# A change to a kernel

A Trainium2 kernel in Tile for eight cores. Each change is traced through the code before it is run; then its result is given, and at the end why.

## The inputs

From the reference program:

~~~python
kernel_name = 'mk_perceiver_d1_seqx_r2_ba9054'
~~~

The reference program's inputs, by name, type and shape, before any split over the cores:

~~~text
x: bfloat16 [64, 32, 512]
ctx_1024: bfloat16 [64, 257, 512]
mask_Bx1x1xS2_fk0: bfloat16 [64, 1, 1, 257]
L0_xattn_Wq: bfloat16 [512, 512]
L0_xattn_bq: bfloat16 [512]
L0_xattn_Wk: bfloat16 [512, 512]
L0_xattn_bk: bfloat16 [512]
L0_xattn_Wv: bfloat16 [512, 512]
L0_xattn_bv: bfloat16 [512]
L0_xattn_Wo: bfloat16 [512, 512]
L0_xattn_bo: bfloat16 [512]
L0_attn_in_proj_w: bfloat16 [512, 2048]
L0_attn_conv_w: bfloat16 [1024, 1, 4]
L0_attn_conv_b: bfloat16 [1024]
L0_attn_x_proj_w: bfloat16 [1024, 33]
L0_attn_dt_w: bfloat16 [1024]
L0_attn_dt_b: bfloat16 [1024]
L0_attn_A_log: bfloat16 [1024, 16]
L0_attn_D: bfloat16 [1024]
L0_attn_out_proj_w: bfloat16 [1024, 512]
L0_ffn_w1: bfloat16 [2048, 512]
L0_ffn_b1: bfloat16 [2048]
L0_ffn_w2: bfloat16 [512, 2048]
L0_ffn_b2: bfloat16 [512]
~~~

## The kernel

This version passes the check below.

~~~python
import ml_dtypes
import numpy as np
import concourse.bass as bass
import concourse.tile as tile
from concourse import mybir
AF = mybir.ActivationFunctionType
OP = mybir.AluOpType
AX = mybir.AxisListType
BF = mybir.dt.bfloat16
F32 = mybir.dt.float32
PSUM = bass.MemoryType.PSUM
DRAM = bass.MemoryType.DRAM
R = 8
NB = 8
T = 32
D = 512
KEYS = 257
G = 4
E = 1024
N = 16
FT = 16
MAGIC = 12582912.0
EPS_LN = 1e-5
EPS_Q = 1e-8
ALL = ("core_a", "core_b", "hbm")
def input_shard_spec():
    return {
        "x": (ALL, None, None),
        "ctx_1024": (ALL, None, None),
        "mask_Bx1x1xS2_fk0": (ALL, None, None, None),
        "L0_ffn_w1": (ALL, None),
        "L0_ffn_w2": (ALL, None),
    }
def _tables():
    p = np.arange(128)
    t_of, b_of = p // 8, p % 8
    qb = p // 16
    ident = np.eye(128)
    bmask = (b_of[:, None] == qb[None, :]).astype(np.float32)
    tsel = (t_of[:, None] == np.arange(16)[None, :]).astype(np.float32)
    tselx = np.repeat(tsel, 128, axis=1)
    cpos = np.zeros((128, 16, 16, 8))
    for t in range(16):
        cpos[:, t, t, :] = (qb[:, None] == np.arange(8)[None, :])
    a = np.concatenate([ident, bmask, tsel], axis=1)
    b = np.concatenate([tselx, cpos.reshape(128, 2048)], axis=1)
    return a.astype(ml_dtypes.bfloat16), b.astype(ml_dtypes.bfloat16)
def kernel(tc, ins, outs):
    nc = tc.nc
    PE, V, S, P, SY = nc.tensor, nc.vector, nc.scalar, nc.gpsimd, nc.sync
    out = outs[0]
    tab_a_np, tab_b_np = _tables()
    tab_a = nc.inline_tensor(tab_a_np, name="tab_a")
    tab_b = nc.inline_tensor(tab_b_np, name="tab_b")
    groups = [list(range(R))]
    cst = tc.tile_pool(name="cst", bufs=1)
    dr = tc.tile_pool(name="dr", bufs=1, space=DRAM)
    with cst as c, dr as dp:
        ta = c.tile([128, 272], BF, name="ta")
        ident, bmask, tsel = ta[:, 0:128], ta[:, 128:256], ta[:, 256:272]
        identf = c.tile([128, 128], F32, name="identf")
        onesf = c.tile([128, 128], F32, name="onesf")
        onesb = c.tile([1, 128], BF, name="onesb")
        x_sb = c.tile([128, 2, D], BF, name="x_sb")
        x2 = c.tile([128, 2, D], F32, name="x2")
        x3 = c.tile([128, 2, D], F32, name="x3")
        eps_t = c.tile([128, 2], F32, name="eps_t")
        wg = c.tile([128, R, 2048], BF, name="wg")
        wsg = c.tile([128, R, 66], F32, name="wsg")
        wsmine = c.tile([128, 66], F32, name="wsmine")
        mxs = c.tile([128, 8], F32, name="mxs")
        mxg = c.tile([128, R, 1], F32, name="mxg")
        mxg2 = c.tile([128, R, 1], F32, name="mxg2")
        res = c.tile([128, 2, D], BF, name="res")
        resg0 = c.tile([128, R, D], BF, name="resg0")
        resg1 = c.tile([128, R, D], BF, name="resg1")
        win = c.tile([128, 4, 2 * E], BF, name="win")
        wout = c.tile([128, 8, D], BF, name="wout")
        wxp = c.tile([128, 8, 33], BF, name="wxp")
        cw = c.tile([128, 8, 4], BF, name="cw")
        cwf = c.tile([128, 8, 4], F32, name="cwf")
        cb = c.tile([8, 128], BF, name="cb")
        cbT = c.tile([128, 8], F32, name="cbT")
        cdiag = c.tile([128, 8, 4, 128], BF, name="cdiag")
        dtw = c.tile([128, E], BF, name="dtw")
        dtb = c.tile([128, E], BF, name="dtb")
        Dbc = c.tile([128, E], BF, name="Dbc")
        Abc = c.tile([128, E], BF, name="Abc")
        al = c.tile([128, 8, N], BF, name="al")
        V.memset(onesf[:], 1.0)
        V.memset(onesb[:], 1.0)
        V.memset(eps_t[:, 0:1], EPS_LN)
        V.memset(eps_t[:, 1:2], -0.5)
        SY.dma_start(out=ta[:], in_=tab_a[:, :])
        SY.dma_start(out=x_sb[:], in_=ins["x"][:, :, :].rearrange("b (a t) d -> t b a d", a=2))
        with tc.collective(
            replica_groups=groups,
            shared_outs=[wg[:], wsg[:], mxg[:], mxg2[:], resg0[:], resg1[:]],
            sems=5,
        ) as cc:
            sem_w, sem_m1, sem_m2, sem_r0, sem_r1 = cc.sems
            def layernorm(pool, src, stats, dst, ai):
                V.bn_stats(stats[:, 0:6], src)
                V.bn_aggr(stats[:, 6:8], stats[:, 0:6])
                P.tensor_tensor(stats[:, 7:8], stats[:, 7:8], eps_t[:, 0:1], OP.add)
                P.tensor_tensor(stats[:, 7:8], stats[:, 7:8], eps_t[:, 1:2], OP.pow)
                V.tensor_scalar(dst, src, stats[:, 6:7], stats[:, 7:8], OP.subtract, OP.mult)
            with (
                tc.tile_pool(name="att", bufs=1) as at,
                tc.tile_pool(name="attw", bufs=2) as aw,
                tc.tile_pool(name="attc", bufs=4) as ac,
                tc.tile_pool(name="atr", bufs=2, space=PSUM) as p_tr,
                tc.tile_pool(name="amm", bufs=2, space=PSUM) as p_mm,
                tc.tile_pool(name="as", bufs=3, space=PSUM) as p_s,
                tc.tile_pool(name="apv", bufs=1, space=PSUM) as p_pv,
            ):
                ctxl = at.tile([8, D], BF, name="ctxl")
                wmine = at.tile([128, 2048], BF, name="wmine")
                KTl = at.tile([128, G, NB], BF, name="KTl")
                ctxTl = at.tile([128, 4, NB], BF, name="ctxTl")
                wq = at.tile([128, 4, D], BF, name="wq", tag="e4")
                wk = at.tile([128, 4, D], BF, name="wk")
                wv = at.tile([128, 4, D], BF, name="wv")
                wo = at.tile([128, 4, D], BF, name="wo")
                bo = at.tile([1, D], BF, name="bo")
                bqkv = at.tile([12, 128], BF, name="bqkv")
                bT = at.tile([128, 12], F32, name="bT")
                Vl = at.tile([8, D], BF, name="Vl")
                Vlms = [at.tile([4, 2, G, 128], BF, name=f"Vlm{i}") for i in range(2)]
                mk = at.tile([128, NB, KEYS], BF, name="mk")
                xn = at.tile([128, 2, D], BF, name="xn", tag="e2")
                xnT = at.tile([128, 4, 256], BF, name="xnT")
                Qb = at.tile([128, NB, G, 4, T], BF, name="Qb")
                OT = at.tile([128, G, 256], BF, name="OT")
                ws = at.tile([128, 12], F32, name="ws")
                dg = at.tile([64, 64], F32, name="dg")
                w_in = lambda k: ins[k][:, :].rearrange("(k p) m -> p k m", p=128)
                c_in = ins["ctx_1024"]
                ctx = {}
                def load_ctx(b):
                    ctx[b] = ac.tile([128, 2, D], BF, name="ctx")
                    (SY if b % 2 else S).dma_start(
                        out=ctx[b][:], in_=c_in[b, 0:256, :].rearrange("(k p) d -> p k d", p=128))
                load_ctx(0)
                load_ctx(1)
                SY.dma_start(out=wq[:], in_=w_in("L0_xattn_Wq"))
                S.dma_start(out=wk[:], in_=w_in("L0_xattn_Wk"))
                SY.dma_start(out=ctxl[:], in_=c_in[:, 256, :])
                S.dma_start(out=wv[:], in_=w_in("L0_xattn_Wv"))
                load_ctx(2)
                load_ctx(3)
                for i, nm in enumerate(("bq", "bk", "bv")):
                    SY.dma_start(out=bqkv[4 * i:4 * i + 4, :],
                                 in_=ins["L0_xattn_" + nm][:].rearrange("(g p) -> g p", p=128))
                SY.dma_start(out=mk[:], in_=ins["mask_Bx1x1xS2_fk0"][:, 0, 0, :].partition_broadcast(128))
                SY.dma_start(out=wo[:], in_=w_in("L0_xattn_Wo"))
                SY.dma_start(out=bo[:], in_=ins["L0_xattn_bo"][None, :])
                SY.dma_start(out=win[:], in_=ins["L0_attn_in_proj_w"][:, :].rearrange("(k p) m -> p k m", p=128))
                S.dma_start(out=wout[:], in_=ins["L0_attn_out_proj_w"][:, :].rearrange("(k p) m -> p k m", p=128))
                SY.dma_start(out=wxp[:], in_=ins["L0_attn_x_proj_w"][:, :].rearrange("(k p) m -> p k m", p=128))
                SY.dma_start(out=cw[:], in_=ins["L0_attn_conv_w"][:, 0, :].rearrange("(k p) m -> p k m", p=128))
                SY.dma_start(out=cb[:], in_=ins["L0_attn_conv_b"][:].rearrange("(k p) -> k p", p=128))
                SY.dma_start(out=al[:], in_=ins["L0_attn_A_log"][:, :].rearrange("(k p) m -> p k m", p=128))
                S.dma_start(out=dtw[:], in_=ins["L0_attn_dt_w"][:].partition_broadcast(128))
                S.dma_start(out=dtb[:], in_=ins["L0_attn_dt_b"][:].partition_broadcast(128))
                S.dma_start(out=Dbc[:], in_=ins["L0_attn_D"][:].partition_broadcast(128))
                P.memset(Qb[:], 0.0)
                for v_ in Vlms:
                    P.memset(v_[:], 0.0)
                V.tensor_copy(identf[:], ident)
                ptb = p_tr.tile([128, 1024], BF, name="tr")
                PE.transpose(ptb[:, 0:12], bqkv[:], ident[0:12, 0:12])
                V.tensor_copy(bT[:], ptb[:, 0:12])
                st = at.tile([128, 2, 8], F32, name="st")
                for a in range(2):
                    layernorm(at, x_sb[:, a], st[:, a], xn[:, a], a)
                pt = p_tr.tile([128, 1024], BF, name="tr")
                for a in range(2):
                    for k in range(4):
                        PE.transpose(pt[:, k * 256 + a * 128:k * 256 + a * 128 + 128],
                                     xn[:, a, k * 128:(k + 1) * 128], ident)
                V.tensor_copy(xnT[:].rearrange("p k t -> p (k t)"), pt[:])
                V.tensor_scalar(bT[:, 0:4], bT[:, 0:4], float(1.0 / np.sqrt(32.0)), None, OP.mult)
                for g in range(G):
                    pq = p_mm.tile([128, 512], F32, name="mm")
                    for k in range(4):
                        PE.matmul(pq[:, 0:256], wq[:, k, g * 128:(g + 1) * 128], xnT[:, k, :],
                                  start=(k == 0), stop=(k == 3))
                    for h in range(4):
                        s = slice(32 * h, 32 * h + 32)
                        o = Qb[s, :, g, h, :]
                        i = pq[s, 0:256].rearrange("p (t b) -> p b t", b=NB)
                        if h % 2:
                            V.tensor_scalar(o, i, float(1.0 / np.sqrt(32.0)), bT[s, g:g + 1], OP.mult, OP.add)
                        else:
                            S.activation(o, i, AF.Identity, bias=bT[s, g:g + 1], scale=float(1.0 / np.sqrt(32.0)))
                pl = p_tr.tile([128, 1024], BF, name="tr")
                for k in range(4):
                    PE.transpose(pl[:, k * 8:k * 8 + 8], ctxl[:, k * 128:(k + 1) * 128], ident[0:8, 0:8])
                V.tensor_copy(ctxTl[:].rearrange("p k b -> p (k b)"), pl[:, 0:32])
                pk = p_mm.tile([128, 512], F32, name="mm")
                for g in range(G):
                    for k in range(4):
                        PE.matmul(pk[:, g * 8:g * 8 + 8], wk[:, k, g * 128:(g + 1) * 128], ctxTl[:, k, :],
                                  start=(k == 0), stop=(k == 3))
                V.tensor_tensor(KTl[:], pk[:, 0:32].rearrange("p (g b) -> p g b", g=G),
                                bT[:, 4:8].unsqueeze(2).to_broadcast([128, G, NB]), OP.add)
                pv = p_mm.tile([128, 512], F32, name="mm")
                for k in range(4):
                    PE.matmul(pv[0:8, :], ctxTl[:, k, :], wv[:, k, :], start=(k == 0), stop=(k == 3))
                V.tensor_copy(Vl[:], pv[0:8, :])
                w1n = at.tile([128, 2, D], BF, name="w1n", tag="e2")
                w2n = at.tile([64, 2048], BF, name="w2n", tag="e4")
                SY.dma_start(out=w1n[:], in_=ins["L0_ffn_w1"][:, :].rearrange("(j p) d -> p j d", p=128))
                SY.dma_start(out=w2n[:], in_=ins["L0_ffn_w2"][:, :])
                def weights_quant():
                    V.tensor_reduce(ws[:, 0:2], w1n[:], AX.X, OP.max, apply_absolute_value=True)
                    V.tensor_reduce(ws[0:64, 2:3], w2n[:], AX.X, OP.max, apply_absolute_value=True)
                    V.memset(ws[64:128, 2:3], 1.0)
                    V.tensor_scalar(ws[:, 3:6], ws[:, 0:3], EPS_Q, float(1.0 / 127.0), OP.max, OP.mult)
                    V.reciprocal(ws[:, 6:9], ws[:, 3:6])
                    V.tensor_copy(wsmine[:, 0:2], ws[:, 3:5])
                    w1f = at.tile([128, 2, D], F32, name="w1f", tag="wf")
                    w1i = at.tile([128, 2, D], BF, name="w1i", tag="wi")
                    for j in range(2):
                        P.tensor_scalar(w1f[:, j], w1n[:, j], ws[:, 6 + j:7 + j], MAGIC, OP.mult, OP.add)
                    P.tensor_scalar(w1f[:], w1f[:], MAGIC + 127.0, MAGIC - 128.0, OP.min, OP.max)
                    P.tensor_scalar(w1i[:], w1f[:], -MAGIC, 1.0, OP.add, OP.mult)
                    p1 = p_tr.tile([128, 1024], BF, name="tr")
                    for j in range(2):
                        for k in range(4):
                            PE.transpose(p1[:, k * 256 + j * 128:k * 256 + j * 128 + 128],
                                         w1i[:, j, k * 128:(k + 1) * 128], ident)
                    V.tensor_copy(wmine[:, 0:1024], p1[:])
                    w2i = at.tile([64, 2048], BF, name="w2i", tag="wi")
                    for j in range(2):
                        s = slice(1024 * j, 1024 * j + 1024)
                        w2f = at.tile([64, 1024], F32, name="w2f", tag="wf")
                        P.tensor_scalar(w2f[:], w2n[:, s], ws[0:64, 8:9], MAGIC, OP.mult, OP.add)
                        P.tensor_scalar(w2f[:], w2f[:], MAGIC + 127.0, MAGIC - 128.0, OP.min, OP.max)
                        P.tensor_scalar(w2i[:, s], w2f[:], -MAGIC, 1.0, OP.add, OP.mult)
                    p2 = p_tr.tile([128, 1024], BF, name="tr")
                    for f in range(FT):
                        PE.transpose(p2[:, f * 64:(f + 1) * 64], w2i[:, f * 128:(f + 1) * 128], ident[0:64, 0:64])
                    V.tensor_copy(wmine[:, 1024:2048], p2[:])
                    V.tensor_scalar(dg[:], identf[0:64, 0:64], ws[0:64, 5:6], None, OP.mult)
                    p3 = p_mm.tile([128, 512], F32, name="mm")
                    PE.matmul(p3[:, 0:64], onesf[0:64, :], dg[:], start=True, stop=True)
                    V.tensor_copy(wsmine[:, 2:66], p3[:, 0:64])
                    inc = cc.remote_dma_broadcast_einops(wg[:], wmine[:], remote_sem=sem_w, repeat="R p f -> S p R f")
                    inc += cc.remote_dma_broadcast_einops(wsg[:], wsmine[:], remote_sem=sem_w, repeat="R p f -> S p R f")
                    cc.wait_inc(sem_w, inc, acquire=[wg[:], wsg[:]])
                def mamba_params():
                    pt = p_tr.tile([128, 1024], BF, name="tr")
                    PE.transpose(pt[:, 0:8], cb[:], ident[0:8, 0:8])
                    V.tensor_copy(cbT[:], pt[:, 0:8])
                    P.tensor_copy(cwf[:], cw[:])
                    for e in range(8):
                        for k in range(4):
                            P.tensor_scalar(cdiag[:, e, k, :], ident, cwf[:, e, k:k + 1], 1.0, OP.mult, OP.mult)
                    alr = at.tile([128, 8, NB, N], BF, name="alr")
                    P.tensor_copy(alr[:], al[:].unsqueeze(2).to_broadcast([128, 8, NB, N]))
                    pt = p_tr.tile([128, 1024], BF, name="tr")
                    for e in range(8):
                        PE.transpose(pt[:, e * 128:(e + 1) * 128], alr[:, e].rearrange("p b n -> p (b n)"), ident)
                    S.activation(Abc[:], pt[:], AF.Exp)
                def attend(b, KT, VV):
                    mkf = aw.tile([128, KEYS], F32, name="mkf")
                    P.tensor_scalar(mkf[:], mk[:, b, :], -1.0e9, 1.0, OP.mult, OP.mult)
                    pt0 = p_tr.tile([128, 1024], BF, name="tr")
                    ptl = p_tr.tile([128, 1024], BF, name="tr")
                    Pb = aw.tile([128, G, KEYS], BF, name="Pb")
                    sm = aw.tile([128, 12], F32, name="sm")
                    for g in range(G):
                        ps = p_s.tile([128, 512], F32, name="s")
                        PE.matmul(ps[:, 0:KEYS], Qb[:, b, g].rearrange("p h t -> p (h t)"), KT[:, g, b % 2, :],
                                  start=True, stop=True)
                        ns = aw.tile([128, KEYS], F32, name="ns")
                        V.tensor_tensor_reduce(ns[:], ps[:, 0:KEYS], mkf[:], -1.0, 3.0e38, OP.add, OP.min,
                                               sm[:, g:g + 1])
                        S.activation(Pb[:, g, :], ns[:], AF.Exp, bias=sm[:, g:g + 1], scale=-1.0,
                                     accum_out=sm[:, 4 + g:5 + g])
                        V.reciprocal(sm[:, 8 + g:9 + g], sm[:, 4 + g:5 + g])
                        P.tensor_scalar(Pb[:, g, :], Pb[:, g, :], sm[:, 8 + g:9 + g], 1.0, OP.mult, OP.mult)
                        for k in range(2):
                            PE.transpose(pt0[:, (k * G + g) * 128:(k * G + g + 1) * 128],
                                         Pb[:, g, k * 128:(k + 1) * 128], ident)
                    PT = aw.tile([128, 2, G, 128], BF, name="PT")
                    V.tensor_copy(PT[:].rearrange("p k g m -> p (k g m)"), pt0[:])
                    PE.transpose(ptl[0:4, 0:128], Pb[:, :, 256], ident)
                    PTl = aw.tile([4, 128], BF, name="PTl")
                    V.tensor_copy(PTl[:], ptl[0:4, 0:128])
                    po = p_pv.tile([128, G, 128], F32, name="pv")
                    for g in range(G):
                        for k in range(2):
                            PE.matmul(po[:, g, :], VV[:, b % 2, k, g * 128:(g + 1) * 128], PT[:, k, g, :],
                                      start=(k == 0), stop=False)
                        PE.matmul(po[:, g, :], Vlms[b // 2 % 2][:, b % 2, g, :], PTl[:], start=False, stop=True)
                    for h in range(4):
                        s = slice(32 * h, 32 * h + 32)
                        V.tensor_tensor(OT[s].rearrange("p g (t b) -> p g t b", b=NB)[:, :, :, b],
                                        po[s, :, 32 * h:32 * h + 32],
                                        bT[s, 8:12].unsqueeze(2).to_broadcast([32, G, T]), OP.add)
                for bp in range(0, NB, 2):
                    ctxT = aw.tile([128, 4, 2, 256], BF, name="ctxT")
                    KT = aw.tile([128, G, 2, KEYS], BF, name="KT")
                    VV = aw.tile([128, 2, 2, D], BF, name="VV")
                    for b in (bp, bp + 1):
                        if b + 2 < NB and b >= 2:
                            load_ctx(b + 2)
                        pc = p_tr.tile([128, 1024], BF, name="tr")
                        for k in range(4):
                            for j in range(2):
                                PE.transpose(pc[:, k * 256 + j * 128:k * 256 + j * 128 + 128],
                                             ctx[b][:, j, k * 128:(k + 1) * 128], ident)
                        V.tensor_copy(ctxT[:, :, b % 2, :], pc[:].rearrange("p (k t) -> p k t", k=4))
                    for g in range(G):
                        pk = p_mm.tile([128, 512], F32, name="mm")
                        for k in range(4):
                            PE.matmul(pk[:], wk[:, k, g * 128:(g + 1) * 128],
                                      ctxT[:, k, :, :].rearrange("p b t -> p (b t)"),
                                      start=(k == 0), stop=(k == 3))
                        S.activation(KT[:, g, :, 0:256], pk[:].rearrange("p (b t) -> p b t", b=2),
                                     AF.Identity, bias=bT[:, 4 + g:5 + g])
                    P.tensor_copy(KT[:, :, :, 256], KTl[:, :, bp:bp + 2])
                    for g in range(G):
                        SY.dma_start(out=Vlms[bp // 2 % 2][g:g + 1, :, g, :], in_=Vl[bp:bp + 2, g * 128:(g + 1) * 128])
                    for b in (bp, bp + 1):
                        for j in range(2):
                            pv = p_mm.tile([128, 512], F32, name="mm")
                            for k in range(4):
                                PE.matmul(pv[:], ctxT[:, k, b % 2, j * 128:(j + 1) * 128], wv[:, k, :],
                                          start=(k == 0), stop=(k == 3))
                            S.activation(VV[:, b % 2, j, :], pv[:], AF.Copy)
                    for b in (bp, bp + 1):
                        attend(b, KT, VV)
                    if bp == 2:
                        weights_quant()
                    if bp == 4:
                        mamba_params()
                for a in range(2):
                    pp = p_mm.tile([128, 512], F32, name="mm")
                    PE.matmul(pp[:], onesb[:], bo[:], start=True, stop=False)
                    for g in range(G):
                        PE.matmul(pp[:], OT[:, g, a * 128:(a + 1) * 128], wo[:, g, :],
                                  start=False, stop=(g == 3))
                    V.tensor_tensor(x2[:, a], pp[:], x_sb[:, a], OP.add)
            with (
                tc.tile_pool(name="mam", bufs=1) as m,
                tc.tile_pool(name="mdA", bufs=3) as mw,
                tc.tile_pool(name="mg", bufs=2) as mg,
            ):
                tb = m.tile([128, 4096], BF, name="tb")
                xn2 = m.tile([128, 2, D], BF, name="xn2")
                xnT2 = m.tile([128, 4, 256], BF, name="xnT2")
                uT = m.tile([128, 8, 24 + 256], BF, name="uT")
                xcT = m.tile([128, 8, 256], BF, name="xcT")
                zs = m.tile([128, 2, E], BF, name="zs")
                bc_ = m.tile([128, 2, 33], F32, name="bc_")
                Bx = m.tile([128, 2, 128], BF, name="Bx")
                Cx = m.tile([128, 2, 128], BF, name="Cx")
                cbd = m.tile([128, 2, 17], F32, name="cbd")
                CT = m.tile([128, 2, 16], BF, name="CT")
                Wd = m.tile([128, 2, 2048], BF, name="Wd")
                Cp = m.tile([128, 2, 2048], BF, name="Cp")
                dt = m.tile([128, 2, E], BF, name="dt")
                dtp = m.tile([128, 2, E], F32, name="dtp")
                dtx = m.tile([128, 2, E], BF, name="dtx")
                xD = m.tile([128, 2, E], BF, name="xD")
                yy = m.tile([128, 2, E], BF, name="yy")
                yT = m.tile([128, 2, 8, 128], BF, name="yT")
                dtd = [dp.tile([16, NB, E], BF, name=f"dtd{a}") for a in range(2)]
                S.dma_start(out=tb[:], in_=tab_b[:, :])
                with (
                    tc.tile_pool(name="mtr", bufs=2, space=PSUM) as p_tr,
                    tc.tile_pool(name="mmm", bufs=4, space=PSUM) as p_mm,
                ):
                    P.memset(uT[:, :, 0:24], 0.0)
                    st = m.tile([128, 2, 8], F32, name="st")
                    for a in range(2):
                        layernorm(m, x2[:, a], st[:, a], xn2[:, a], a)
                    pt = p_tr.tile([128, 1024], BF, name="tr")
                    for a in range(2):
                        for k in range(4):
                            PE.transpose(pt[:, k * 256 + a * 128:k * 256 + a * 128 + 128],
                                         xn2[:, a, k * 128:(k + 1) * 128], ident)
                    V.tensor_copy(xnT2[:].rearrange("p k t -> p (k t)"), pt[:])
                    for e in range(0, 8, 2):
                        pu = p_mm.tile([128, 512], F32, name="mm")
                        for e2 in range(2):
                            for k in range(4):
                                PE.matmul(pu[:, e2 * 256:(e2 + 1) * 256], win[:, k, (e + e2) * 128:(e + e2 + 1) * 128],
                                          xnT2[:, k, :], start=(k == 0), stop=(k == 3))
                        V.tensor_copy(uT[:, e:e + 2, 24:], pu[:].rearrange("p (e t) -> p e t", e=2))
                    for e in range(8):
                        pc = p_mm.tile([128, 512], F32, name="mm")
                        for k in range(4):
                            PE.matmul(pc[:, 0:256], cdiag[:, e, k, :], uT[:, e, k * 8:k * 8 + 256],
                                      start=(k == 0), stop=(k == 3))
                        S.activation(xcT[:, e, :], pc[:, 0:256], AF.Silu, bias=cbT[:, e:e + 1])
                    for a in range(2):
                        for hf in range(2):
                            pz = p_mm.tile([128, 512], F32, name="mm")
                            for k in range(4):
                                PE.matmul(pz[:], xnT2[:, k, a * 128:(a + 1) * 128],
                                          win[:, k, E + hf * 512:E + (hf + 1) * 512], start=(k == 0), stop=(k == 3))
                            S.activation(zs[:, a, hf * 512:(hf + 1) * 512], pz[:], AF.Silu)
                    for a in range(2):
                        px = p_mm.tile([128, 512], F32, name="mm")
                        for e in range(8):
                            PE.matmul(px[:, 0:33], xcT[:, e, a * 128:(a + 1) * 128], wxp[:, e, :],
                                      start=(e == 0), stop=(e == 7))
                        V.tensor_copy(bc_[:, a, :], px[:, 0:33])
                        V.scalar_tensor_tensor(dtp[:, a], dtw[:], bc_[:, a, 32:33], dtb[:], OP.mult, OP.add)
                        S.activation(dt[:, a], dtp[:, a], AF.Softplus)
                        SY.dma_start(out=dtd[a][:].rearrange("t b d -> (t b) d"), in_=dt[:, a])
                        px = p_tr.tile([128, 1024], BF, name="tr")
                        for e in range(8):
                            PE.transpose(px[:, e * 128:(e + 1) * 128], xcT[:, e, a * 128:(a + 1) * 128], ident)
                        V.tensor_tensor(dtx[:, a], dt[:, a], px[:], OP.mult)
                        V.tensor_tensor(xD[:, a], Dbc[:], px[:], OP.mult)
                        V.tensor_tensor(Bx[:, a].rearrange("p (b n) -> p b n", b=NB),
                                        bmask.rearrange("p (b n) -> p b n", b=NB),
                                        bc_[:, a, 0:16].unsqueeze(1).to_broadcast([128, NB, N]), OP.mult)
                        V.tensor_tensor(Wd[:, a].rearrange("p (t m) -> p t m", t=16),
                                        tb[:, 0:2048].rearrange("p (t m) -> p t m", t=16),
                                        Bx[:, a].unsqueeze(1).to_broadcast([128, 16, 128]), OP.mult)
                        V.tensor_tensor(Cx[:, a].rearrange("p (b n) -> p b n", b=NB),
                                        bmask.rearrange("p (b n) -> p b n", b=NB),
                                        bc_[:, a, 16:32].unsqueeze(1).to_broadcast([128, NB, N]), OP.mult)
                        pct = p_mm.tile([128, 512], F32, name="mm")
                        PE.matmul(pct[:, 0:16], Cx[:, a], tsel, start=True, stop=True)
                        V.tensor_copy(CT[:, a], pct[:, 0:16])
                        P.tensor_tensor(Cp[:, a].rearrange("p (t m) -> p t m", t=16),
                                        tb[:, 2048:4096].rearrange("p (t m) -> p t m", t=16),
                                        CT[:, a].unsqueeze(2).to_broadcast([128, 16, 128]), OP.mult)
                        V.tensor_tensor(cbd[:, a, 0:16], bc_[:, a, 0:16], bc_[:, a, 16:32], OP.mult)
                        V.tensor_reduce(cbd[:, a, 16:17], cbd[:, a, 0:16], AX.X, OP.add)
                        V.scalar_tensor_tensor(xD[:, a], dtx[:, a], cbd[:, a, 16:17], xD[:, a], OP.mult, OP.add)
                with (
                    tc.tile_pool(name="mh", bufs=2, space=PSUM) as p_h,
                    tc.tile_pool(name="my", bufs=1, space=PSUM) as p_y,
                    tc.tile_pool(name="mo", bufs=1, space=PSUM) as p_o,
                ):
                    TC = 2
                    dAs = {}
                    def make_dA(t0):
                        a = t0 // 16
                        db = mw.tile([128, TC, E], BF, name="db")
                        src = dtd[a][t0 % 16:t0 % 16 + TC].rearrange("t b d -> b t d")
                        for b in range(NB):
                            (SY if b % 2 else S).dma_start(
                                out=db[b * 16:(b + 1) * 16], in_=src[b].partition_broadcast(16))
                        da = mw.tile([128, TC, E], BF, name="da")
                        for j in range(TC):
                            eng = P if (t0 + j) % 2 else V
                            eng.tensor_tensor(db[:, j], db[:, j], Abc[:], OP.mult)
                        S.activation(da[:], db[:], AF.Exp, scale=-1.0)
                        for j in range(TC):
                            dAs[t0 + j] = da[:, j]
                    make_dA(0)
                    make_dA(2)
                    g_prev = [None, None]
                    h_prev = [None, None]
                    for a in range(2):
                        py = [p_y.tile([128, 512], F32, name=f"y{hf}") for hf in range(2)]
                        for tl in range(16):
                            t = a * 16 + tl
                            if t % TC == 0 and t + 2 * TC < T:
                                make_dA(t + 2 * TC)
                            for hf in range(2):
                                s = slice(hf * 512, (hf + 1) * 512)
                                if t > 0:
                                    g = mg.tile([128, 512], BF, name=f"g{hf}")
                                    V.tensor_tensor(g[:], h_prev[hf][:], dAs[t][:, s], OP.mult)
                                    g_prev[hf] = g
                                if t < T - 1:
                                    ph = p_h.tile([128, 512], F32, name=f"h{hf}")
                                    PE.matmul(ph[:], Wd[:, a, tl * 128:(tl + 1) * 128], dtx[:, a, s],
                                              start=True, stop=(t == 0))
                                    if t > 0:
                                        PE.matmul(ph[:], ident, g[:], start=False, stop=True)
                                    h_prev[hf] = ph
                                if t > 0:
                                    PE.matmul(py[hf][:], Cp[:, a, tl * 128:(tl + 1) * 128], g[:],
                                              start=(t == 1 or tl == 0), stop=(tl == 15))
                        for hf in range(2):
                            s = slice(hf * 512, (hf + 1) * 512)
                            V.tensor_tensor(yy[:, a, s], py[hf][:], xD[:, a, s], OP.add)
                        V.tensor_tensor(yy[:, a], yy[:, a], zs[:, a], OP.mult)
                        pt = p_o.tile([128, 1024], BF, name="yt")
                        for e in range(8):
                            PE.transpose(pt[:, e * 128:(e + 1) * 128], yy[:, a, e * 128:(e + 1) * 128], ident)
                        S.activation(yT[:, a].rearrange("p e t -> p (e t)"), pt[:], AF.Copy)
                        po = p_o.tile([128, 512], F32, name="po")
                        for e in range(8):
                            PE.matmul(po[:], yT[:, a, e, :], wout[:, e, :], start=(e == 0), stop=(e == 7))
                        V.tensor_tensor_reduce(x3[:, a], po[:], x2[:, a], 1.0, -3.0e38, OP.add, OP.max, mxs[:, a:a + 1])
            with (
                tc.tile_pool(name="ffn", bufs=1) as f_,
                tc.tile_pool(name="ftr", bufs=1, space=PSUM) as p_tr,
                tc.tile_pool(name="fsm", bufs=1, space=PSUM) as p_sm,
                tc.tile_pool(name="fmm", bufs=3, space=PSUM) as p_mm,
            ):
                ln3 = f_.tile([128, 2, D], F32, name="ln3")
                xi = f_.tile([128, 2, D], BF, name="xi")
                xiT = f_.tile([128, 4, 256], BF, name="xiT")
                u = f_.tile([128, FT, 256], F32, name="u")
                hi = f_.tile([128, FT, 256], BF, name="hi")
                b1n = f_.tile([16, 128], BF, name="b1n")
                b1 = f_.tile([128, 4, FT], F32, name="b1")
                b2 = f_.tile([128, D], BF, name="b2")
                b2i = f_.tile([128, D], F32, name="b2i")
                sc2 = f_.tile([128, D], F32, name="sc2")
                x3b = f_.tile([128, 2, D], F32, name="x3b")
                row = f_.tile([1, 8], F32, name="row")
                q = f_.tile([128, 8], F32, name="q")
                hm = f_.tile([128, FT + 2], F32, name="hm")
                SY.dma_start(out=b1n[:], in_=ins["L0_ffn_b1"][:].rearrange("(f p) -> f p", p=128))
                SY.dma_start(out=b2[:], in_=ins["L0_ffn_b2"][:].partition_broadcast(128))
                pb = p_tr.tile([128, 1024], BF, name="tr")
                PE.transpose(pb[:, 0:16], b1n[:], ident[0:16, 0:16])
                V.tensor_copy(b1[:, 0, :], pb[:, 0:16])
                sw1 = wsg[:, :, 0:2]
                st = f_.tile([128, 2, 8], F32, name="st")
                for a in range(2):
                    layernorm(f_, x3[:, a], st[:, a], ln3[:, a], a)
                    V.tensor_scalar(mxs[:, 2 + a:3 + a], mxs[:, a:a + 1], st[:, a, 6:7], st[:, a, 7:8],
                                    OP.subtract, OP.mult)
                V.tensor_tensor(mxs[:, 4:5], mxs[:, 2:3], mxs[:, 3:4], OP.max)
                def global_max(src, gathered, sem, dst):
                    inc = cc.remote_dma_broadcast_einops(gathered[:], src, remote_sem=sem, repeat="R p f -> S p R f")
                    cc.wait_inc(sem, inc, acquire=[gathered[:]])
                    V.tensor_reduce(hm[:, FT:FT + 1], gathered[:, :, 0], AX.X, OP.max)
                    ps = p_sm.tile([128, 128], F32, name="sm")
                    PE.transpose(ps[0:1, :], hm[:, FT:FT + 1], identf[:])
                    V.tensor_reduce(row[:, 0:1], ps[0:1, :], AX.X, OP.max)
                    V.tensor_scalar(row[:, 0:1], row[:, 0:1], EPS_Q, float(1.0 / 255.0), OP.max, OP.mult)
                    V.reciprocal(row[:, 1:2], row[:, 0:1])
                    pr = p_sm.tile([128, 128], F32, name="sm")
                    PE.matmul(pr[:, 0:2], onesf[0:1, :], row[:, 0:2], start=True, stop=True)
                    V.tensor_copy(dst, pr[:, 0:2])
                global_max(mxs[:, 4:5], mxg, sem_m1, q[:, 0:2])
                px = p_tr.tile([128, 1024], BF, name="tr")
                for a in range(2):
                    V.tensor_scalar(ln3[:, a], ln3[:, a], q[:, 1:2], MAGIC, OP.mult, OP.add)
                    V.tensor_scalar(ln3[:, a], ln3[:, a], MAGIC, MAGIC + 255.0, OP.max, OP.min)
                    V.tensor_scalar(xi[:, a], ln3[:, a], -MAGIC, None, OP.add)
                    for k in range(4):
                        PE.transpose(px[:, k * 256 + a * 128:k * 256 + a * 128 + 128],
                                     xi[:, a, k * 128:(k + 1) * 128], ident)
                V.tensor_copy(xiT[:].rearrange("p k t -> p (k t)"), px[:])
                b1f = lambda i: b1[:, i, :].rearrange("p (r j) -> p r j", j=2)
                V.tensor_scalar(b1f(1), sw1, q[:, 0:1], None, OP.mult)
                V.reciprocal(b1[:, 2, :], b1[:, 1, :])
                V.tensor_tensor(b1[:, 1, :], b1[:, 0, :], b1[:, 2, :], OP.mult)
                V.tensor_scalar(b1[:, 1, :], b1[:, 1, :], MAGIC, MAGIC, OP.add, OP.subtract)
                V.tensor_tensor(b1f(3), b1f(1), sw1, OP.mult)
                for r in range(R):
                    pm = p_mm.tile([128, 512], F32, name="mm")
                    for j in range(2):
                        for k in range(4):
                            PE.matmul(pm[:, j * 256:(j + 1) * 256],
                                      wg[:, r, k * 256 + j * 128:k * 256 + j * 128 + 128], xiT[:, k, :],
                                      start=(k == 0), stop=(k == 3))
                    for j in range(2):
                        S.activation(u[:, 2 * r + j, :], pm[:, j * 256:(j + 1) * 256], AF.Relu,
                                     bias=b1[:, 3, 2 * r + j:2 * r + j + 1], scale=wsg[:, r, j:j + 1])
                    V.tensor_reduce(hm[:, 2 * r:2 * r + 2], u[:, 2 * r:2 * r + 2, :], AX.X, OP.max)
                V.tensor_reduce(mxs[:, 5:6], hm[:, 0:FT], AX.X, OP.max)
                V.tensor_tensor(mxs[:, 5:6], mxs[:, 5:6], q[:, 0:1], OP.mult)
                global_max(mxs[:, 5:6], mxg2, sem_m2, q[:, 2:4])
                V.tensor_tensor(q[:, 4:5], q[:, 0:1], q[:, 3:4], OP.mult)
                magic = f_.tile([128, 1], F32, name="magic")
                P.memset(magic[:], MAGIC)
                for i in range(4):
                    s = u[:, 4 * i:4 * i + 4, :]
                    V.tensor_scalar(s, s, q[:, 4:5], MAGIC, OP.mult, OP.add)
                    V.tensor_scalar(hi[:, 4 * i:4 * i + 4, :], s, MAGIC + 255.0, MAGIC, OP.min, OP.subtract)
                sw2 = wsg[:, :, 2:66]
                r8 = lambda ap: ap.rearrange("p (r d) -> p r d", r=R)
                V.tensor_scalar(r8(sc2[:]), sw2, q[:, 2:3], None, OP.mult)
                V.reciprocal(b2i[:], sc2[:])
                V.tensor_tensor(b2i[:], b2i[:], b2[:], OP.mult)
                V.tensor_scalar(b2i[:], b2i[:], MAGIC, MAGIC, OP.add, OP.subtract)
                V.tensor_tensor(b2i[:], b2i[:], sc2[:], OP.mult)
                for a in range(2):
                    P.tensor_tensor(x3b[:, a], x3[:, a], b2i[:], OP.add)
                for a in range(2):
                    pm = p_mm.tile([128, 512], F32, name="mm")
                    for f in range(FT):
                        PE.matmul(pm[:], hi[:, f, a * 128:(a + 1) * 128], wg[:, :, 1024 + f * 64:1024 + (f + 1) * 64],
                                  start=(f == 0), stop=(f == FT - 1))
                    V.tensor_tensor(sc2[:] if False else ln3[:, a], pm[:], sc2[:], OP.mult)
                    V.tensor_tensor(res[:, a], ln3[:, a], x3b[:, a], OP.add)
                    rg, sm_ = (resg0, sem_r0) if a == 0 else (resg1, sem_r1)
                    inc = cc.remote_dma_broadcast_einops(rg[:], res[:, a], remote_sem=sm_, repeat="R p f -> S p R f")
                    cc.wait_inc(sm_, inc, acquire=[rg[:]])
        ov = out[:, :, :].rearrange("(r b) (a t) d -> a t b r d", r=R, a=2)
        for a, rg in ((0, resg0), (1, resg1)):
            for r in range(R):
                (SY if r % 2 else S).dma_start(out=ov[a, :, :, r], in_=rg[:, r])
~~~

## The check

Each version is built for the chip and then run in the instruction-level simulator with its race detector on. The run must end, and the outputs must be finite and agree with the reference within bounds. A version can fail by a data race, a semaphore race, a deadlock, NaN or inf, wrong values, a read of memory that it has not written, or a refusal by the build. The simulator fills memory that was never written with NaN and refuses most reads of bytes that still belong to an earlier tile. Tile gives a tile its slot at its first write; tiles of one tag take their slots in the order in which the code first writes them, while other ready work may be reordered; a deadlock over slots is found when the kernel is built.

## Change 1, to the kernel above

~~~diff
--- before.py
+++ after.py
@@ -109,9 +109,9 @@
                 tc.tile_pool(name="att", bufs=1) as at,
                 tc.tile_pool(name="attw", bufs=2) as aw,
                 tc.tile_pool(name="attc", bufs=4) as ac,
-                tc.tile_pool(name="atr", bufs=2, space=PSUM) as p_tr,
+                tc.tile_pool(name="atr", bufs=3, space=PSUM) as p_tr,
                 tc.tile_pool(name="amm", bufs=2, space=PSUM) as p_mm,
-                tc.tile_pool(name="as", bufs=3, space=PSUM) as p_s,
+                tc.tile_pool(name="as", bufs=2, space=PSUM) as p_s,
                 tc.tile_pool(name="apv", bufs=1, space=PSUM) as p_pv,
             ):
                 ctxl = at.tile([8, D], BF, name="ctxl")
@@ -139,31 +139,32 @@
                 ctx = {}
                 def load_ctx(b):
                     ctx[b] = ac.tile([128, 2, D], BF, name="ctx")
-                    (SY if b % 2 else S).dma_start(
+                    SY.dma_start(
                         out=ctx[b][:], in_=c_in[b, 0:256, :].rearrange("(k p) d -> p k d", p=128))
                 load_ctx(0)
+                SY.dma_start(out=wk[:], in_=w_in("L0_xattn_Wk"))
                 load_ctx(1)
-                SY.dma_start(out=wq[:], in_=w_in("L0_xattn_Wq"))
-                S.dma_start(out=wk[:], in_=w_in("L0_xattn_Wk"))
-                SY.dma_start(out=ctxl[:], in_=c_in[:, 256, :])
-                S.dma_start(out=wv[:], in_=w_in("L0_xattn_Wv"))
-                load_ctx(2)
-                load_ctx(3)
+                SY.dma_start(out=wv[:], in_=w_in("L0_xattn_Wv"))
                 for i, nm in enumerate(("bq", "bk", "bv")):
                     SY.dma_start(out=bqkv[4 * i:4 * i + 4, :],
                                  in_=ins["L0_xattn_" + nm][:].rearrange("(g p) -> g p", p=128))
+                SY.dma_start(out=ctxl[:], in_=c_in[:, 256, :])
+                SY.dma_start(out=wq[:], in_=w_in("L0_xattn_Wq"))
                 SY.dma_start(out=mk[:], in_=ins["mask_Bx1x1xS2_fk0"][:, 0, 0, :].partition_broadcast(128))
-                SY.dma_start(out=wo[:], in_=w_in("L0_xattn_Wo"))
-                SY.dma_start(out=bo[:], in_=ins["L0_xattn_bo"][None, :])
-                SY.dma_start(out=win[:], in_=ins["L0_attn_in_proj_w"][:, :].rearrange("(k p) m -> p k m", p=128))
-                S.dma_start(out=wout[:], in_=ins["L0_attn_out_proj_w"][:, :].rearrange("(k p) m -> p k m", p=128))
-                SY.dma_start(out=wxp[:], in_=ins["L0_attn_x_proj_w"][:, :].rearrange("(k p) m -> p k m", p=128))
+                load_ctx(2)
+                load_ctx(3)
                 SY.dma_start(out=cw[:], in_=ins["L0_attn_conv_w"][:, 0, :].rearrange("(k p) m -> p k m", p=128))
                 SY.dma_start(out=cb[:], in_=ins["L0_attn_conv_b"][:].rearrange("(k p) -> k p", p=128))
                 SY.dma_start(out=al[:], in_=ins["L0_attn_A_log"][:, :].rearrange("(k p) m -> p k m", p=128))
-                S.dma_start(out=dtw[:], in_=ins["L0_attn_dt_w"][:].partition_broadcast(128))
-                S.dma_start(out=dtb[:], in_=ins["L0_attn_dt_b"][:].partition_broadcast(128))
-                S.dma_start(out=Dbc[:], in_=ins["L0_attn_D"][:].partition_broadcast(128))
+                SY.dma_start(out=wo[:], in_=w_in("L0_xattn_Wo"))
+                SY.dma_start(out=bo[:], in_=ins["L0_xattn_bo"][None, :])
+                def late_loads():
+                    SY.dma_start(out=win[:], in_=ins["L0_attn_in_proj_w"][:, :].rearrange("(k p) m -> p k m", p=128))
+                    SY.dma_start(out=wxp[:], in_=ins["L0_attn_x_proj_w"][:, :].rearrange("(k p) m -> p k m", p=128))
+                    SY.dma_start(out=dtw[:], in_=ins["L0_attn_dt_w"][:].partition_broadcast(128))
+                    SY.dma_start(out=dtb[:], in_=ins["L0_attn_dt_b"][:].partition_broadcast(128))
+                    SY.dma_start(out=Dbc[:], in_=ins["L0_attn_D"][:].partition_broadcast(128))
+                    SY.dma_start(out=wout[:], in_=ins["L0_attn_out_proj_w"][:, :].rearrange("(k p) m -> p k m", p=128))
                 P.memset(Qb[:], 0.0)
                 for v_ in Vlms:
                     P.memset(v_[:], 0.0)
@@ -220,29 +221,27 @@
                     V.tensor_scalar(ws[:, 3:6], ws[:, 0:3], EPS_Q, float(1.0 / 127.0), OP.max, OP.mult)
                     V.reciprocal(ws[:, 6:9], ws[:, 3:6])
                     V.tensor_copy(wsmine[:, 0:2], ws[:, 3:5])
-                    w1f = at.tile([128, 2, D], F32, name="w1f", tag="wf")
+                    w1f = at.tile([128, 2, D], F32, name="w1f")
                     w1i = at.tile([128, 2, D], BF, name="w1i", tag="wi")
                     for j in range(2):
                         P.tensor_scalar(w1f[:, j], w1n[:, j], ws[:, 6 + j:7 + j], MAGIC, OP.mult, OP.add)
-                    P.tensor_scalar(w1f[:], w1f[:], MAGIC + 127.0, MAGIC - 128.0, OP.min, OP.max)
-                    P.tensor_scalar(w1i[:], w1f[:], -MAGIC, 1.0, OP.add, OP.mult)
+                        P.tensor_scalar(w1i[:, j], w1f[:, j], -MAGIC, 1.0, OP.add, OP.mult)
                     p1 = p_tr.tile([128, 1024], BF, name="tr")
                     for j in range(2):
                         for k in range(4):
                             PE.transpose(p1[:, k * 256 + j * 128:k * 256 + j * 128 + 128],
                                          w1i[:, j, k * 128:(k + 1) * 128], ident)
-                    V.tensor_copy(wmine[:, 0:1024], p1[:])
+                    V.tensor_scalar(wmine[:, 0:1024], p1[:], 127.0, -128.0, OP.min, OP.max)
                     w2i = at.tile([64, 2048], BF, name="w2i", tag="wi")
-                    for j in range(2):
-                        s = slice(1024 * j, 1024 * j + 1024)
-                        w2f = at.tile([64, 1024], F32, name="w2f", tag="wf")
+                    for j in range(4):
+                        s = slice(512 * j, 512 * j + 512)
+                        w2f = at.tile([64, 512], F32, name="w2f", tag=f"wf2{j % 2}")
                         P.tensor_scalar(w2f[:], w2n[:, s], ws[0:64, 8:9], MAGIC, OP.mult, OP.add)
-                        P.tensor_scalar(w2f[:], w2f[:], MAGIC + 127.0, MAGIC - 128.0, OP.min, OP.max)
                         P.tensor_scalar(w2i[:, s], w2f[:], -MAGIC, 1.0, OP.add, OP.mult)
                     p2 = p_tr.tile([128, 1024], BF, name="tr")
                     for f in range(FT):
                         PE.transpose(p2[:, f * 64:(f + 1) * 64], w2i[:, f * 128:(f + 1) * 128], ident[0:64, 0:64])
-                    V.tensor_copy(wmine[:, 1024:2048], p2[:])
+                    V.tensor_scalar(wmine[:, 1024:2048], p2[:], 127.0, -128.0, OP.min, OP.max)
                     V.tensor_scalar(dg[:], identf[0:64, 0:64], ws[0:64, 5:6], None, OP.mult)
                     p3 = p_mm.tile([128, 512], F32, name="mm")
                     PE.matmul(p3[:, 0:64], onesf[0:64, :], dg[:], start=True, stop=True)
@@ -334,10 +333,12 @@
                             S.activation(VV[:, b % 2, j, :], pv[:], AF.Copy)
                     for b in (bp, bp + 1):
                         attend(b, KT, VV)
+                    if bp == 0:
+                        late_loads()
                     if bp == 2:
-                        weights_quant()
-                    if bp == 4:
-                        mamba_params()
+                        with tc.high_priority(-1500):
+                            weights_quant()
+                            mamba_params()
                 for a in range(2):
                     pp = p_mm.tile([128, 512], F32, name="mm")
                     PE.matmul(pp[:], onesb[:], bo[:], start=True, stop=False)
~~~

### Trace

1. Hunks in order.
 - PSUM pools: `atr` bufs 2→3, `as` bufs 3→2; tags `tr`, `s`.
 - Loads: `load_ctx` always on SY; the order of wk, wv, bqkv, ctxl, wq, mk, ctx 2 and 3, cw, cb, al, wo, bo changes; win, wxp, dtw, dtb, Dbc, wout move into `late_loads()`.
 - `weights_quant`: `w1f` loses tag `wf`; the P clamp passes go; the clamp moves to the PSUM evacuation into `wmine`; `w2f` becomes four [64,512] pieces on tags `wf20`/`wf21`.
 - The bp loop: `late_loads()` after pair 0; `weights_quant()` and `mamba_params()` both after pair 2, under `tc.high_priority(-1500)`.

2. PSUM banks. Before: 2+2+3+1 = 8. After: 3+2+2+1 = 8. A `tr` tile is 1024 bf16 = 2048 bytes, one bank; `pv` is 4·128·4 = 2048, one bank. All 8 banks fit.

3. Does `s` with two slots deadlock? In `attend`, each `ps` is written by one matmul and read by one `V.tensor_tensor_reduce`, then released. Trip g=2 waits for the reduce of g=0, which depends on `mkf` and an `ns` slot. `ns` (two slots) is released by the Exp of an earlier g. No cycle appears.

4. `tr` with three slots in `attend`: `pt0` is first written at g=0, `ptl` after the g loop and the `PT` copy. One `attend` holds at most two. A third slot only loosens this.

5. Loads and their readers. `ctx` has four slots in tag `ctx`: loads 0, 1, 2, 3, then 4 at b=2, 5 at b=3, 6 at b=4, 7 at b=5. `load_ctx(4)` reuses the slot of ctx[0], last read by the transposes at b=0, which stand earlier in the code. The guard `b + 2 < NB and b >= 2` is unchanged, so b=6 and 7 load nothing. SY holding load 4 waits for pair-0 transposes, and those need ctx 0 and ident, both issued earlier on SY, and a `tr` slot. No cycle.

6. Early consumers: `bqkv` is loaded before its transpose; `ctxl`, `wq`, `wk`, `wv`, `mk` are all written before the first read in code order. `wo` and `bo` are read after the bp loop. `cw`, `cb`, `al` are read in `mamba_params`, now after pair 2; their loads stand before the loop.

7. Late loads: who reads `win`, `wxp`, `dtw`, `dtb`, `Dbc`, `wout`? The mamba section: `win` in the `pu` and `pz` matmuls, `wxp` in `px`, `dtw`/`dtb` in `scalar_tensor_tensor`, `Dbc` in `xD`, `wout` in `po`. `late_loads()` is called at bp=0, once, before all of them. The closure names `ins`, `win` and the rest are in scope. Every tile is written under its own name before its first read.

8. Tags `e2` and `e4`: `xn` and `w1n` share `e2`, `wq` and `w2n` share `e4`, both bufs=1. `w1n` DMA follows the xn transposes; `w2n` follows the Q matmuls. With `wq` loaded later, `w2n` on SY still stands after it in tag order. The SY queue holds `w1n`, `w2n` before the Vlms DMAs; their waits are on the xn transposes and Q projection, which need `wq` and `x_sb` from earlier on SY. Closed.

9. SBUF growth in `at` and nearby. Before, tag `wf` held max(2·512·4, 1024·4) = 4096 bytes per partition. After: `w1f` 4096, `wf20` 2048, `wf21` 2048, so 4096 bytes more. Does the total still fit?
 Pool `c`: ta 544, identf 512, onesf 512, onesb 256, x_sb 2048, x2 4096, x3 4096, eps_t 8, wg 32768, wsg 2112, wsmine 264, mxs 32, mxg 32, mxg2 32, res 2048, resg0 8192, resg1 8192, win 16384, wout 8192, wxp 528, cw 64, cwf 128, cb 256, cbT 32, cdiag 8192, dtw, dtb, Dbc, Abc 2048 each = 8192, al 256. Sum: 107968.
 Pool `at`: ctxl 1024, wmine 4096, KTl 64, ctxTl 64, e4 4096, wk, wv, wo 12288, bo 1024, bqkv 256, bT 48, Vl 1024, Vlms 2·2048, mk 4112, e2 2048, xnT 2048, Qb 8·4·4·32·2 = 8192, OT 2048, ws 48, dg 256, st 64, wi 4096, alr 2048, plus w1f and the two pieces 8192. Sum: 61232.
 Pool `aw` (×2): mkf 1028, Pb 2056, sm 48, ns 1028, PT 2048, PTl 256, ctxT 4096, KT 4112, VV 4096 = 18768; doubled 37536. `ac`: 4·2048 = 8192.
 Total: 107968 + 61232 + 37536 + 8192 = 214928, and about 208 KiB is 212992. The excess is 1936 bytes.

10. Is that count sound against the passing version? The same sum before the change is 214928 − 4096 = 210832, inside 212992 by 2160 bytes. Rounding small tiles up only raises it: with 32-byte rounding, eps_t, wsg, wsmine, wxp, bT, ws, mkf, ns, Pb, sm, KT, mk add at most about 400 bytes, still under. So the passing code agrees with a 212992 limit. The Trainium skill's page on SBUF gives 224 KiB active less 16 KiB of DMA-descriptor scratch, "≈208 KiB usable". Nothing frees these tiles inside the `with` block, since each tag keeps its slots for the pool's life. The excess is therefore real unless the builder's limit is above 208 KiB.

11. Quantisation values. w·(1/scale) lies within about ±127, so w+MAGIC rounds to an integer, and −MAGIC gives an integer exact in bf16. Transposes are exact, and the later min 127 / max −128 gives the same result as the early clamp. `V.tensor_scalar` takes one PSUM bf16 input and writes bf16 SBUF, which is legal. The w2 pieces cover 4·512 = 2048 columns; j=2 reuses `wf20` after the `w2i` write of j=0.

12. Moved blocks. `weights_quant` reads `w1n`, `w2n`, `identf`, `onesf`, all written earlier. Its sends on `sem_w` run once, with one `cc.wait_inc` as before. `mamba_params` is called once, at bp=2 instead of bp=4; it reads `cw`, `cb`, `al` and writes `cdiag`, `cbT`, `Abc` before the mamba section. Its `tr` tiles follow p1 and p2 in tag order, and each is freed by a single copy or activation. A lower priority delays the chain, but its inputs never depend on pair 4, so no cycle of waits is printed. How `tc.high_priority` treats a negative argument is not printed.

13. Weighing. Data order, values, semaphores and PSUM banks close. The one fault is space: splitting `wf` into `w1f`, `wf20` and `wf21` adds 4096 bytes where 2160 remained, leaving the attention pools about 1936 bytes past 208 KiB per partition. That would be met at build, before anything runs. The remaining doubt is the exact limit, given only as approximately 208 KiB. The forecast is a refusal for lack of SBUF.

Verdict before the run: the build refuses it (chance of passing: 36 in 100).

### Result

The version was refused by the build.

~~~text
ValueError: Not enough space for pool "attc" with 8 kb per partition, max_allocated=0 in MemoryType.SB. There was 5.625 kb per partition left
Pool allocated at kernel.py:129
~~~

## Trying a fix

Steps 9, 10 and 13 found this fault: `attc` wants 8 kb where 5.625 remain, 2432 bytes short. The unshared `w1f` sets it off. Putting its two 2048-byte halves on `wf20` and `wf21` returns 4096 bytes and keeps two alternating buffers and every load.

~~~diff
--- before.py
+++ after.py
@@ -222,9 +222,9 @@
                     V.reciprocal(ws[:, 6:9], ws[:, 3:6])
                     V.tensor_copy(wsmine[:, 0:2], ws[:, 3:5])
-                    w1f = at.tile([128, 2, D], F32, name="w1f")
                     w1i = at.tile([128, 2, D], BF, name="w1i", tag="wi")
                     for j in range(2):
-                        P.tensor_scalar(w1f[:, j], w1n[:, j], ws[:, 6 + j:7 + j], MAGIC, OP.mult, OP.add)
-                        P.tensor_scalar(w1i[:, j], w1f[:, j], -MAGIC, 1.0, OP.add, OP.mult)
+                        w1f = at.tile([128, D], F32, name="w1f", tag=f"wf2{j % 2}")
+                        P.tensor_scalar(w1f[:], w1n[:, j], ws[:, 6 + j:7 + j], MAGIC, OP.mult, OP.add)
+                        P.tensor_scalar(w1i[:, j], w1f[:], -MAGIC, 1.0, OP.add, OP.mult)
                     p1 = p_tr.tile([128, 1024], BF, name="tr")
                     for j in range(2):
~~~

With 4096 bytes returned, 9.625 kb remain before `attc`, which takes 8. Each half of `w1f` is last read by its `w1i` write, before `w2f` reuses the tag on the same engine, so no cycle of slots arises. The values are unchanged. The remaining risk is what the refusal hid: the negative `tc.high_priority` argument and the order of `tr` tiles under it. Chance of passing: 86 in 100.

The patched version passed the check.

The run confirms that the space fits and that nothing behind the refusal fails, the negative `tc.high_priority` included; it was not run on a chip. The patch cures the fault and adds only the order that sharing brings: the first `w2f` pieces wait for the last reads of the `w1f` halves. Separate storage for `w1f` is given up. Putting `w2f` and `w1f` back on tag `wf` would also mend it, at the price of the alternating pieces.

## Why change 1 failed

The rule is in the message and in how Tile counts: a pool must fit in the bytes left, and while tiles of one tag share slots sized to the largest, distinct tags add. Before the change the single slot of `wf` served `w1f` and `w2f` in turn. `attc` did not grow; it is only the pool at which the space ran out.

On a chip. The build refuses this version, so no program exists and nothing reaches a chip.

The trace in hindsight. Step 9 decided it, adding the pools and naming the split of `wf` as 4096 more bytes. Its sum of 214928 recounts correctly.

False: step 9, "The excess is 1936 bytes", repeated in step 13; the message gives 8 − 5.625 KiB = 2432. Also false is step 13, "2160 remained": the message implies 4096 − 2432 = 1664. Step 10's 2160 is a correct subtraction, but only for the sum before rounding. Rounding to 32 bytes adds 336, and against a limit of 212992 another 160 are not explained by printed lines.

The doubt in steps 10 and 13, whether the limit lies above 208 KiB, is settled as far as the case needs: the space did run out. Step 12 left the negative `tc.high_priority` open; the message says nothing of it, but the patched version keeps it and passes.

To carry over. When a change takes tiles off a shared tag, adds or enlarges a tile, or raises `bufs` in a nearly full SBUF, add up the per-tag maxima anew, each rounded and multiplied by its number of slots, for every pool open at once; the pool that is refused may be a later one that did not grow.
